# A change to a kernel

A Trainium2 kernel in raw Bass for eight cores. Each change is traced through the code before it is run; then its result is given, and at the end why.

## The reference

~~~python
import numpy as np
import jax
import jax.numpy as jnp
def _softmax(x, axis=-1):
    return jax.nn.softmax(x, axis=axis)
def _gelu(x):
    return jax.nn.gelu(x, approximate=True)
def _silu(x):
    return jax.nn.silu(x)
def _sigmoid(x):
    return jax.nn.sigmoid(x)
def _layernorm(x, axis=-1, eps=1e-5):
    m = jnp.mean(x, axis=axis, keepdims=True)
    v = jnp.var(x, axis=axis, keepdims=True)
    return (x - m) / jnp.sqrt(v + eps)
def _scatter_add(tgt, idx, src, axis=0):
    return tgt.at[idx].add(src)
def _segment_sum(src, seg, n):
    return jax.ops.segment_sum(src, seg, n)
kernel_name = 'mk_seq_postln_d1_jaxref_1024_3ed59e'
def setup_inputs(seed: int = 0):
    np.random.seed(seed)
    _w = jnp.asarray
    def _L0_attn_setup():
        import jax, jax.numpy as jnp
        import numpy as np
        import math
        D_MODEL = 1024
        N_HEADS = 16
        HEAD_DIM = D_MODEL // N_HEADS
        ROT_DIM = min(32, D_MODEL // 4)
        def _xavier(key, fan_in, fan_out):
            lim = math.sqrt(6.0 / (fan_in + fan_out))
            return jax.random.uniform(key, (fan_in, fan_out), jnp.float32, -lim, lim)
        key = jax.random.key(seed)
        ks = jax.random.split(key, 6)
        x = jax.random.normal(ks[0], (2, 2048, D_MODEL), jnp.float32)
        Wq = _xavier(ks[1], D_MODEL, D_MODEL)
        Wk = _xavier(ks[2], D_MODEL, D_MODEL)
        Wv = _xavier(ks[3], D_MODEL, D_MODEL)
        Wr = _xavier(ks[4], D_MODEL, N_HEADS * ROT_DIM)
        Wo = _xavier(ks[5], D_MODEL, D_MODEL)
        z = jnp.zeros((D_MODEL,), jnp.float32)
        zr = jnp.zeros((N_HEADS * ROT_DIM,), jnp.float32)
        return {'x': x, 'Wq': Wq, 'bq': z, 'Wk': Wk, 'bk': z, 'Wv': Wv, 'bv': z, 'Wr': Wr, 'br': zr, 'Wo': Wo, 'bo': z}
    _L0_attn_in = _L0_attn_setup()
    def _L0_ffn_setup():
        import jax, jax.numpy as jnp
        import numpy as np
        B, S, D, O, E, K = (4, 2048, 1024, 1024, 8, 2)
        key = jax.random.key(seed)
        ks = jax.random.split(key, 5)
        scale_in = 1.0 / np.sqrt(D)
        x = jax.random.normal(ks[0], (B, S, D), dtype=jnp.float32)
        gate_w = jax.random.uniform(ks[1], (E, D), jnp.float32, -scale_in, scale_in)
        gate_b = jax.random.uniform(ks[2], (E,), jnp.float32, -scale_in, scale_in)
        expert_w = jax.random.uniform(ks[3], (E, D, O), jnp.float32, -scale_in, scale_in)
        expert_b = jax.random.uniform(ks[4], (E, O), jnp.float32, -scale_in, scale_in)
        return {'x': x, 'gate_w': gate_w, 'gate_b': gate_b, 'expert_w': expert_w, 'expert_b': expert_b}
    _L0_ffn_in = _L0_ffn_setup()
    _d = {
        "L0_attn_x": _L0_attn_in["x"],
        "L0_attn_Wq": _L0_attn_in["Wq"],
        "L0_attn_bq": _L0_attn_in["bq"],
        "L0_attn_Wk": _L0_attn_in["Wk"],
        "L0_attn_bk": _L0_attn_in["bk"],
        "L0_attn_Wv": _L0_attn_in["Wv"],
        "L0_attn_bv": _L0_attn_in["bv"],
        "L0_attn_Wr": _L0_attn_in["Wr"],
        "L0_attn_br": _L0_attn_in["br"],
        "L0_attn_Wo": _L0_attn_in["Wo"],
        "L0_attn_bo": _L0_attn_in["bo"],
        "L0_ffn_gate_w": _L0_ffn_in["gate_w"],
        "L0_ffn_gate_b": _L0_ffn_in["gate_b"],
        "L0_ffn_expert_w": _L0_ffn_in["expert_w"],
        "L0_ffn_expert_b": _L0_ffn_in["expert_b"],
    }
    _x0 = _d["L0_attn_x"]
    _d["L0_attn_x"] = jax.random.normal(jax.random.fold_in(jax.random.key(seed), 1), (4, 4096, 1024), dtype=_x0.dtype)
    del _x0
    return _d
def reference(L0_attn_x, L0_attn_Wq, L0_attn_bq, L0_attn_Wk, L0_attn_bk, L0_attn_Wv, L0_attn_bv, L0_attn_Wr, L0_attn_br, L0_attn_Wo, L0_attn_bo, L0_ffn_gate_w, L0_ffn_gate_b, L0_ffn_expert_w, L0_ffn_expert_b):
    def _L0_attn_ref(x, Wq, bq, Wk, bk, Wv, bv, Wr, br, Wo, bo):
        import jax, jax.numpy as jnp
        import numpy as np
        import math
        D_MODEL = 1024
        N_HEADS = 16
        HEAD_DIM = D_MODEL // N_HEADS
        ROT_DIM = min(32, D_MODEL // 4)
        def _xavier(key, fan_in, fan_out):
            lim = math.sqrt(6.0 / (fan_in + fan_out))
            return jax.random.uniform(key, (fan_in, fan_out), jnp.float32, -lim, lim)
        B, S, _ = x.shape
        H, Dh, Dr = (N_HEADS, HEAD_DIM, ROT_DIM)
        q = (x @ Wq + bq).reshape(B, S, H, Dh)
        k = (x @ Wk + bk).reshape(B, S, H, Dh)
        v = (x @ Wv + bv).reshape(B, S, H, Dh)
        r = (x @ Wr + br).reshape(B, S, H, Dr)
        q = jnp.concatenate([q, r], axis=-1)
        k = jnp.concatenate([k, r], axis=-1)
        scale = 1.0 / math.sqrt(Dh + Dr)
        scores = jnp.einsum('bqhd,bkhd->bhqk', q * scale, k)
        attn = jax.nn.softmax(scores, axis=-1)
        out = jnp.einsum('bhqk,bkhd->bqhd', attn, v).reshape(B, S, H * Dh)
        return out @ Wo + bo
    def _L0_ffn_ref(x, gate_w, gate_b, expert_w, expert_b):
        import jax, jax.numpy as jnp
        import numpy as np
        B, S, D, O, E, K = (4, 2048, 1024, 1024, 8, 2)
        logits = jnp.einsum('bsd,ed->bse', x, gate_w) + gate_b
        if K < E:
            topv, topi = jax.lax.top_k(logits, K)
            keep = jax.nn.one_hot(topi, E, dtype=jnp.float32).sum(axis=-2)
            logits = jnp.where(keep > 0, logits, -jnp.inf)
        gate_score = jax.nn.softmax(logits, axis=-1)
        expert_out = jnp.einsum('bsd,edo->bseo', x, expert_w) + expert_b
        out = jnp.einsum('bseo,bse->bso', expert_out, gate_score)
        return out
    x = L0_attn_x
    x = _layernorm(x + _L0_attn_ref(x, L0_attn_Wq, L0_attn_bq, L0_attn_Wk, L0_attn_bk, L0_attn_Wv, L0_attn_bv, L0_attn_Wr, L0_attn_br, L0_attn_Wo, L0_attn_bo), axis=-1)
    x = _layernorm(x + _L0_ffn_ref(x, L0_ffn_gate_w, L0_ffn_gate_b, L0_ffn_expert_w, L0_ffn_expert_b), axis=-1)
    return x
~~~

## The kernel

This version passes the check below. Parts that the changes do not touch are left out, as marked.

~~~python
import math
import numpy as np
from contextlib import ExitStack
import concourse.bass as bass
import concourse.mybir as mybir
from concourse.bass_utils import run_bass_kernel_spmd
F32 = mybir.dt.float32
BF16 = mybir.dt.bfloat16
U32 = mybir.dt.uint32
AF = mybir.ActivationFunctionType
ALU = mybir.AluOpType
AX = mybir.AxisListType
B, S, D = 4, 4096, 1024
H, DH, DR = 16, 64, 32
DC = DH + DR
SCALE = 1.0 / math.sqrt(DC)
E = 8
SQ = S // 2
NKV = S // 512
NQ = SQ // 512
NKC = S // 128
NTC = SQ // 128
# ... lines 23 to 29 stand in the diff
                          ("wqkvr", [28, 128, D]), ("wo", [D, D]), ("gw_fm", [128, 64]), ("gb", [E]),
                          ("ew", [E, D, D]), ("eb", [E, D]),
                          ("b_fm", [128, 28]), ("bo", [D]),
                          ("ident", [128, 128]), ("cst", [128, NCST])):
        t[name] = nc.dram_tensor(name, shape, F32, kind="ExternalInput")
    t["out"] = nc.dram_tensor("out", [SQ, D], F32, kind="ExternalOutput")
    t["ks"] = nc.dram_tensor("ks", [D, 2 * S], BF16)
    t["rs"] = nc.dram_tensor("rs", [H * DR, 2 * S], BF16)
    t["qs"] = nc.dram_tensor("qs", [D, 2 * SQ], BF16)
    t["nk"] = nc.dram_tensor("nk", [H, 2 * S], BF16)
    t["nq"] = nc.dram_tensor("nq", [H, 2 * SQ], BF16)
# ... lines 41 to 47 stand in the diff
        self.nc, self.st = nc, st
    def sb(self, name, shape, dt=F32):
        return self.st.enter_context(self.nc.sbuf_tensor(name, shape, dt))
    def ps(self, name, shape):
        return self.st.enter_context(self.nc.psum_tensor(name, shape, F32))
    def sem(self, name):
        return self.st.enter_context(self.nc.semaphore(name))
def consts(nc, g):
    m = Mem(nc, g)
    return {"id": m.sb("id_sb", [128, 128]), "idb": m.sb("idb", [128, 128], BF16),
            "onesb": m.sb("onesb", [128, 128], BF16), "b_fm": m.sb("b_fm_sb", [128, 28]),
            "c1024": m.sb("c1024", [128, 1]), "ceps": m.sb("ceps", [128, 1]),
            "czero": m.sb("czero", [128, 1]), "cn30": m.sb("cn30", [128, 1])}
def phase1(nc, t, c, ao, kqv0, s_vst, s_head0):
# ... lines 62 to 65 left out
    with ExitStack() as st:
# ... lines 67 to 98 left out
        s_w = [m.sem("s_w0"), m.sem("s_w1")]
# ... lines 100 to 423 left out
def phase2(nc, t, c, ao, kqv0, s_wo, s_vst, s_head0):
# ... lines 425 to 429 left out
    with ExitStack() as st:
# ... lines 431 to 446 left out
        with nc.Block() as blk:
# ... lines 448 to 533 left out
            def _(e):
                def normalise(bi):
# ... lines 536 to 541 left out
                    t3 = tot[:, :].rearrange("p (q d) -> p q d", q=8, d=DH)
                    e.tensor_add(t3, o3[:, :, 0:DH], o3[:, :, DH + 1:VW]).then_inc(s2nr, 1)
# ... lines 544 to 546 left out
                    e.tensor_mul(dst[:, :, hh * DH:hh * DH + DH], t3, r3).then_inc(s2no, 1)
                for it in range(0, NIT, 2):
# ... lines 549 to 557 left out
                                     p_h[n % NP][:, :]).then_inc(s2p, 1)
                    if it % NKC == LAG and it > NKC:
# ... lines 560 to 574 stand in the diff
        wf = wring[:, 10240:24576].bitcast(F32)
        xq = [wf[:, i * D:(i + 1) * D] for i in range(2)]
# ... lines 577 to 587 stand in the diff
        gb_b = m.sb("gb_b", [128, 8])
        st3 = [m.sb(f"st3{i}", [128, 8]) for i in range(2)]
        lg = m.sb("lg", [128, 128])
        r1 = m.sb("r1", [128, 128])
        r2 = m.sb("r2", [128, 128])
        oh1 = m.sb("oh1", [128, 128])
        oh2 = m.sb("oh2", [128, 128])
        mb = m.sb("mb", [128, 128], BF16)
# ... lines 596 to 603 stand in the diff
        rowf = m.sb("rowf", [128, 32])
# ... lines 605 to 616 stand in the diff
        def inner(x, n, k):
# ... lines 618 to 627 stand in the diff
        s_xb, s_ta, s_ah, s_al, s_y, s_s1 = (m.sem("s_xb"), m.sem("s_ta"), m.sem("s_ah"), m.sem("s_al"),
                                             m.sem("s_y"), m.sem("s_s1"))
# ... lines 630 to 632 left out
        s_hp, s_lp, s_hth, s_htl, s_lgm, s_lg = (m.sem("s_hp"), m.sem("s_lp"), m.sem("s_hth"),
                                                 m.sem("s_htl"), m.sem("s_lgm"), m.sem("s_lg"))
# ... lines 635 to 648 stand in the diff
            m.sem("s_co"))
        s_cd = [m.sem(f"s_cd{i}") for i in range(8)]
# ... lines 651 to 657 stand in the diff
                e.dma_start(cst[:, :], t["cst"][:, :]).then_inc(s_cst, 16)
# ... lines 659 to 666 stand in the diff
                    e.dma_start(xq[tc % 2], t["x_q"][tc * 128:(tc + 1) * 128, :]).then_inc(s_xq[tc % 2], 16)
                    if tc >= 1:
                        e.wait_ge(s_lo, tc)
                        e.dma_start(t["h1s"][(tc - 1) * 128:tc * 128, :],
                                    xrow[(tc - 1) % 2][:, :]).then_inc(s_hd[(tc - 1) % 2], 16)
# ... lines 672 to 677 stand in the diff
                for i in range(8):
# ... lines 679 to 718 stand in the diff
                        e.wait_ge(s_cb, 2 * (tc - 7))
                    for (k, dst) in ((0, y1), (1, y2)):
                        e.indirect_dma_start(dst[tc % 8], None, t["ysc"][:, :],
                                             bass.IndirectOffsetOnAxis(
                                                 ap=slot_i[:, 2 * tc + k:2 * tc + k + 1], axis=0)
                                             ).then_inc(s_yg[tc % 8], 16)
            @blk.tensor
            def _(e):
# ... lines 727 to 738 left out
                def split_product(out, lhs_h, lhs_l, rhs_h, rhs_l):
                    for j in range(8):
                        e.matmul(out, lhs_h(j), rhs_h(j), start=(j == 0), stop=False)
                        e.matmul(out, lhs_h(j), rhs_l(j), start=False, stop=False)
                        mm = e.matmul(out, lhs_l(j), rhs_h(j), start=False, stop=(j == 7))
                    return mm
                def project(tc):
                    for ot in range(2):
# ... lines 747 to 753 left out
                        split_product(bk[2 + slot % 3][:, :],
                                      lambda j: a[:, j * 128:j * 128 + 128],
                                      lambda j: a[:, D + j * 128:D + j * 128 + 128],
                                      lambda j: wo(ot, 0, j), lambda j: wo(ot, 1, j)).then_inc(s_y, 1)
                def h1_transposes(tc):
                    e.wait_ge(s_lo, tc + 1)
                    for (hl, sem, done) in ((0, s_hp, s_hth), (1, s_lp, s_htl)):
# ... lines 761 to 768 left out
                def logits(tc):
# ... lines 770 to 773 left out
                    else:
                        e.wait_ge(s_gwl, 1)
# ... lines 776 to 801 left out
                e.wait_ge(s_tri, 1)
                e.wait_ge(s_lg, NTC)
                e.matmul(bk[7][:, 0:128], triu[:, :], mb[:, :], start=True, stop=False, skip_group_check=True)
                for tc in range(NTC):
                    mm = e.matmul(t3(bk[7][:, (tc + 1) * 8:136], NTC - tc), c["onesb"][:, :],
                                  outer(mb[:, tc * 8:tc * 8 + 8], NTC - tc, 8), start=False,
                                  stop=(tc == NTC - 1), skip_group_check=True)
                mm.then_inc(s_rk, 1)
                for k in range(32):
                    if k % 16 == 0:
                        e.wait_ge(s_ab, 4 * (k // 16 + 1))
# ... lines 813 to 868 stand in the diff
                    for half in range(2):
                        e.wait_ge(s_ta, 2 * tc + half + 1)
                        if tc >= 2:
                            e.wait_ge(s_y, 2 * (tc - 1))
                        e.copy(aT[tc % 2][:, half * 512:half * 512 + 512], bk[half][:, :]).then_inc(s_ah, 1)
                def h1_hi(tc):
# ... lines 875 to 878 left out
                    e.copy(xrow[tc % 2][:, 0:D], ao[:, tc * D:(tc + 1) * D]).then_inc(s_hi, 1)
                def h1T_hi(tc):
# ... lines 881 to 883 left out
                    e.copy(hT[tc % 2][:, 0:D], bk[5][:, :].bitcast(BF16)).then_inc(s_hth, 1)
                e.wait_ge(s_cst, 48)
                e.copy(gw_h[:, :], gw_f[:, :]).then_inc(s_gwh, 1)
                attn_hi(0)
                for tc in range(NTC):
# ... lines 889 to 895 left out
                    e.activation(sq3, s1b[tc % 2], AF.Square, accum_out=st3[tc % 2][:, 2:3]).then_inc(s_sq, 1)
                    e.wait_ge(s_rc, tc + 1)
                    e.activation(st3[tc % 2][:, 7:8], st3[tc % 2][:, 6:7], AF.Sqrt).then_inc(s_sd, 1)
                    h1_hi(tc)
# ... lines 900 to 938 stand in the diff
            @blk.vector
            def _(e):
# ... lines 941 to 946 left out
                def h1T_lo(tc):
# ... lines 948 to 950 left out
                    e.tensor_copy(hT[tc % 2][:, D:2 * D], bk[6][:, :].bitcast(BF16)).then_inc(s_htl, 1)
                def logits_out(tc):
                    e.wait_ge(s_lgm, tc + 1)
                    e.tensor_add(lg[:, tc * 8:tc * 8 + 8], bk[7][:, 0:8], gb_b[:, :]).then_inc(s_lg, 1)
                def stats(sv, s_step, n):
                    e.tensor_scalar(sv[:, 3:4], sv[:, 0:1], sv[:, 1:2], c["c1024"][:, :], op0=ALU.add,
                                    op1=ALU.mult).then_inc(s_step, 1)
# ... lines 958 to 966 left out
                e.wait_ge(s_gwh, 1)
                e.tensor_sub(gw_l[:, :], gw_f[:, :], gw_h[:, :]).then_inc(s_gwl, 1)
# ... lines 969 to 972 left out
                e.tensor_add(bo_b[:, 512:1024], bo_b[:, 512:1024], bk[3][:, :]).then_inc(s_bw, 1)
                for tc in range(NTC):
# ... lines 975 to 994 left out
                    e.tensor_scalar(ao[:, tc * D:(tc + 1) * D], s1b[tc % 2], sv[:, 3:4], sv[:, 7:8],
                                    op0=ALU.subtract, op1=ALU.mult).then_inc(s_h1, 1)
                    e.wait_ge(s_h1, tc + 1)
                    e.wait_ge(s_hi, tc + 1)
                    e.tensor_sub(xrow[tc % 2][:, D:2 * D], ao[:, tc * D:(tc + 1) * D],
                                 xrow[tc % 2][:, 0:D]).then_inc(s_lo, 1)
# ... lines 1001 to 1004 left out
                e.wait_ge(s_lg, NTC)
                e.wait_ge(s_cst, 48)
                e.tensor_reduce(m1, t3(lg[:, :]), AX.X, ALU.max).then_inc(s_rt, 1)
                e.wait_ge(s_rt, 1)
                e.tensor_tensor(t3(r1[:, :]), t3(lg[:, :]), inner(m1, 16, 8), ALU.is_equal).then_inc(s_rt, 1)
                e.wait_ge(s_rt, 2)
                e.tensor_tensor(t3(r2[:, :]), t3(r1[:, :]), outer(W8, 16, 8), ALU.mult).then_inc(s_rt, 1)
                e.wait_ge(s_rt, 3)
                e.tensor_reduce(c1, t3(r2[:, :]), AX.X, ALU.max).then_inc(s_rt, 1)
                e.wait_ge(s_rt, 4)
                e.tensor_tensor(t3(oh1[:, :]), t3(r2[:, :]), inner(c1, 16, 8), ALU.is_equal).then_inc(s_rt, 1)
                e.wait_ge(s_rt, 5)
                e.scalar_tensor_tensor(r1[:, :], oh1[:, :], c["cn30"][:, :], lg[:, :], op0=ALU.mult,
                                       op1=ALU.add).then_inc(s_rt, 1)
                e.wait_ge(s_rt, 6)
                e.tensor_reduce(m2, t3(r1[:, :]), AX.X, ALU.max).then_inc(s_rt, 1)
                e.wait_ge(s_rt, 7)
                e.tensor_tensor(t3(r2[:, :]), t3(r1[:, :]), inner(m2, 16, 8), ALU.is_equal).then_inc(s_rt, 1)
                e.wait_ge(s_rt, 8)
                e.tensor_tensor(t3(r1[:, :]), t3(r2[:, :]), outer(W8, 16, 8), ALU.mult).then_inc(s_rt, 1)
                e.wait_ge(s_rt, 9)
                e.tensor_reduce(c1, t3(r1[:, :]), AX.X, ALU.max).then_inc(s_rt, 1)
                e.wait_ge(s_rt, 10)
                e.tensor_tensor(t3(oh2[:, :]), t3(r1[:, :]), inner(c1, 16, 8), ALU.is_equal).then_inc(s_rt, 1)
                e.wait_ge(s_rt, 11)
                e.tensor_add(mb[:, :], oh1[:, :], oh2[:, :]).then_inc(s_mb, 1)
                e.tensor_sub(dm, m2, m1).then_inc(s_gd, 1)
                e.wait_ge(s_rk, 1)
# ... lines 1033 to 1074 stand in the diff
                    e.tensor_tensor(amat[:, k, :], outer(IO, 16, 128), inner(rowf[:, k], 16, 128),
                                    ALU.is_equal).then_inc(s_ab, 1)
                    e.tensor_tensor(b[:, :, 0:NCOL], outer(IO[:, 0:NCOL], 16, NCOL), inner(colf[:, k], 16, NCOL),
                                    ALU.is_equal).then_inc(s_ab, 1)
                    e.wait_ge(s_ab, 4 * h + 2)
                    e.tensor_scalar(b[:, :, NCOL:2 * NCOL], b[:, :, 0:NCOL], PI, None,
                                    op0=ALU.mult).then_inc(s_ab, 1)
                    e.wait_ge(s_ab, 4 * h + 3)
                    e.tensor_tensor(b[:, :, 0:NCOL], b[:, :, 0:NCOL], inner(TCV[:, k], 16, NCOL),
                                    ALU.mult).then_inc(s_ab, 1)
# ... lines 1085 to 1137 stand in the diff
                    e.scalar_tensor_tensor(y1[p], y1[p], g1[:, tc:tc + 1], ao[:, tc * D:(tc + 1) * D],
                                           op0=ALU.mult, op1=ALU.add).then_inc(s_ca, 1)
                    e.wait_ge(s_ca, tc + 1)
                    for ot in range(2):
                        o = slice(ot * 512, ot * 512 + 512)
# ... lines 1143 to 1149 stand in the diff
                    if tc + 1 < NTC:
                        combine(tc + 1)
# ... lines 1152 to 1155 left out
                    e.tensor_scalar(y1[p], y1[p], sv[:, 3:4], sv[:, 7:8], op0=ALU.subtract,
                                    op1=ALU.mult).then_inc(s_co, 1)
def build():
    nc = bass.Bass("TRN2", target_bir_lowering=False)
    t = declare(nc)
    with ExitStack() as g:
        c = consts(nc, g)
        with ExitStack() as p:
            m = Mem(nc, p)
            ao = m.sb("ao", [128, NTC * D])
            kqv0 = m.sb("kqv0", [128, KQV], BF16)
            s_vst, s_head0, s_wo = m.sem("s_vst"), m.sem("s_head0"), m.sem("s_wo")
            phase1(nc, t, c, ao, kqv0, s_vst, s_head0)
            phase2(nc, t, c, ao, kqv0, s_wo, s_vst, s_head0)
            phase34(nc, t, c, ao, kqv0, s_wo)
# ... lines 1171 to 1182 stand in the diff
          for (k, v) in inputs.items() if k != "L0_attn_x"}
    ident = np.eye(128, dtype=np.float32)
    b_fm = np.ascontiguousarray(np.concatenate(
        [ws["L0_attn_" + n].reshape(-1, 128).T for n in ("bk", "bq", "bv", "br")], axis=1))
    gw_fm = np.ascontiguousarray(ws["L0_ffn_gate_w"].reshape(E, 8, 128).transpose(2, 1, 0).reshape(128, 64))
    cst = constants()
# ... lines 1189 to 1191 left out
    for core in range(8):
        b, half = core // 2, core % 2
        own = xs[b, half * SQ:(half + 1) * SQ]
# ... lines 1195 to 1210 left out
~~~

## The check

Each version is built for the chip and then run in the instruction-level simulator with its race detector on. The run must end, and the outputs must be finite and agree with the reference within bounds. A version can fail by a data race, a semaphore race, a deadlock, NaN or inf, wrong values, a read of memory that it has not written, or a refusal by the build. The simulator fills memory that was never written with NaN and refuses most reads of bytes that still belong to an earlier tile.

## Change 1, to the kernel above

~~~diff
--- before.py
+++ after.py
@@ -23,7 +23,8 @@
 VW = 2 * DH + 1
 VL = NKC * VW
 KQV = 2 * S + 2 * SQ + VL
-NCST = 257
+NCST = 330
+NT = 39
 def declare(nc):
     t = {}
     for (name, shape) in (("xt", [NKV, 128, 8 * 512]), ("x_q", [SQ, D]),
@@ -41,7 +42,7 @@
     t["vscr"] = nc.dram_tensor("vscr", [128, H, VL], BF16)
     t["wsp"] = [nc.dram_tensor(f"wsp{i}", [(E + 1) * 128, 8 * D], BF16) for i in range(2)]
     t["h1s"] = nc.dram_tensor("h1s", [SQ, 2 * D], BF16)
-    t["ysc"] = nc.dram_tensor("ysc", [46 * 128, D], F32)
+    t["ysc"] = nc.dram_tensor("ysc", [NT * 128, D], F32)
     return t
 class Mem:
     def __init__(self, nc, st):
@@ -560,15 +561,13 @@
                         normalise(it // NKC - 1)
                 normalise(H * NB - 1)
 def phase34(nc, t, c, ao, kqv0, s_wo):
-    NT = 23
-    NCOL = 2 * NT
-    NH = 2 * NT
+    NCOL = NT
     with ExitStack() as st:
         m = Mem(nc, st)
         cst = m.sb("cst_sb", [128, NCST])
         triu = m.sb("triu", [128, 128], BF16)
-        wring = m.sb("wring", [128, 3 * 8192], BF16)
-        whalf = [kqv0[:, 0:8192], kqv0[:, 8192:16384]] + [wring[:, i * 8192:(i + 1) * 8192] for i in range(3)]
+        wring = m.sb("wring", [128, 4 * 8192], BF16)
+        whalf = [kqv0[:, 0:8192], kqv0[:, 8192:16384]] + [wring[:, i * 8192:(i + 1) * 8192] for i in range(4)]
         aT = [wring[:, i * 2048:(i + 1) * 2048] for i in range(2)]
         hT = [wring[:, 4096 + i * 2048:4096 + (i + 1) * 2048] for i in range(2)]
         bv_h, bv_l = wring[:, 8192:9216], wring[:, 9216:10240]
@@ -577,11 +576,12 @@
         s1b = [wf[:, (2 + i) * D:(3 + i) * D] for i in range(2)]
         sq3 = wf[:, 4 * D:5 * D]
         bo_b = wf[:, 5 * D:6 * D]
-        xrow = [m.sb(f"xrow{i}", [128, 2 * D], BF16) for i in range(3)]
-        xT = [m.sb(f"xT{i}", [128, 4 * D], BF16) for i in range(2)]
-        ysb = [m.sb(f"ysb{i}", [128, D]) for i in range(3)]
-        eb_h = m.sb("eb_h", [128, D], BF16)
-        eb_l = m.sb("eb_l", [128, D], BF16)
+        xrow = [m.sb(f"xrow{i}", [128, 2 * D], BF16) for i in range(2)]
+        xT2 = m.sb("xT", [128, 4 * D], BF16)
+        xT = [xT2[:, i * 2 * D:(i + 1) * 2 * D] for i in range(2)]
+        ysb2 = m.sb("ysb", [128, 2 * D])
+        ysb = [ysb2[:, i * D:(i + 1) * D] for i in range(2)]
+        ebt = [m.sb(f"ebt{i}", [128, D]) for i in range(3)]
         gw_h = m.sb("gw_h", [128, 64], BF16)
         gw_l = m.sb("gw_l", [128, 64], BF16)
         gw_f = m.sb("gw_f", [128, 64])
@@ -596,8 +596,12 @@
         rk = m.sb("rk", [128, 136])
         mx = m.sb("mx", [128, 64])
         ex = m.sb("ex", [128, 32])
-        wcmp = m.sb("wcmp", [128, NT * 7])
+        wcmp = m.sb("wcmp", [128, 42 * 7])
+        wexp = m.sb("wexp", [128, 42])
+        wsame = m.sb("wsame", [128, NT])
+        wrow = m.sb("wrow", [128, NT])
         widx = m.sb("widx", [128, NT], U32)
+        eidx = m.sb("eidx", [128, NT], U32)
         slots = m.sb("slots", [128, 32])
         slot_i = m.sb("slot_i", [128, 32], U32)
         colf = m.sb("colf", [128, 32])
@@ -605,12 +609,8 @@
         tokf = m.sb("tokf", [128, NCOL])
         tok_i = m.sb("tok_i", [128, NCOL], U32)
         gts = m.sb("gts", [128, 48])
-        gT_h = m.sb("gT_h", [128, 128], BF16)
-        gT_l = m.sb("gT_l", [128, 128], BF16)
-        gm_h = [m.sb(f"gm_h{i}", [128, 128], BF16) for i in range(2)]
-        gm_l = [m.sb(f"gm_l{i}", [128, 128], BF16) for i in range(2)]
-        amat = xT[0][:, :].rearrange("p (k r) -> p k r", k=32, r=128)
-        bmat = xT[1][:, 0:32 * 2 * NCOL].rearrange("p (k r) -> p k r", k=32, r=2 * NCOL)
+        amat = xT2[:, :].rearrange("p (k r) -> p k r", k=32, r=128)
+        bmat = ysb2[:, :].bitcast(BF16)[:, 0:32 * 2 * NCOL].rearrange("p (k r) -> p k r", k=32, r=2 * NCOL)
         bk = [m.ps(f"bank{i}", [128, 512]) for i in range(8)]
         def t3(x, n=16):
             return x.rearrange("p (t e) -> p t e", t=n)
@@ -618,10 +618,12 @@
             return x.rearrange("p (t o) -> p t o", t=n, o=1).to_broadcast([128, n, k])
         def outer(x, n, k):
             return x.rearrange("p (o e) -> p o e", o=1, e=k).to_broadcast([128, n, k])
-        IO, W8, J256, LT = cst[:, 0:128], cst[:, 128:136], cst[:, 136:144], cst[:, 144:208]
-        PI, TCV, RM = cst[:, 208:209], cst[:, 209:241], cst[:, 241:257]
-        s_cst, s_tri, s_ebd = m.sem("s_cst"), m.sem("s_tri"), m.sem("s_ebd")
-        s_gwh, s_gwl, s_ebh, s_ebl = m.sem("s_gwh"), m.sem("s_gwl"), m.sem("s_ebh"), m.sem("s_ebl")
+        IO, W8, J128, LT = cst[:, 0:128], cst[:, 128:136], cst[:, 136:152], cst[:, 152:216]
+        IOX, OWN, PI, TCV = cst[:, 216:258], cst[:, 258:297], cst[:, 297:298], cst[:, 298:330]
+        def tile_of(i):
+            return i % 3 * 13 + i // 3
+        s_cst, s_tri = m.sem("s_cst"), m.sem("s_tri")
+        s_gwh, s_gwl = m.sem("s_gwh"), m.sem("s_gwl")
         s_bo, s_bvh, s_bvl, s_bm, s_bw = (m.sem("s_bo"), m.sem("s_bvh"), m.sem("s_bvl"), m.sem("s_bm"),
                                           m.sem("s_bw"))
         s_xq = [m.sem("s_xq0"), m.sem("s_xq1")]
@@ -635,14 +637,14 @@
         s_rt, s_mb, s_rk, s_wx, s_sl, s_ab, s_tb, s_tok = (
             m.sem("s_rt"), m.sem("s_mb"), m.sem("s_rk"), m.sem("s_wx"), m.sem("s_sl"), m.sem("s_ab"),
             m.sem("s_tb"), m.sem("s_tok"))
-        s_gd, s_gx, s_g, s_gt, s_gth, s_gtl, s_gm = (
-            m.sem("s_gd"), m.sem("s_gx"), m.sem("s_g"), m.sem("s_gt"), m.sem("s_gth"), m.sem("s_gtl"),
-            m.sem("s_gm"))
-        s_xr = [m.sem(f"s_xr{i}") for i in range(3)]
-        s_w = [m.sem(f"s_w{i}") for i in range(5)]
+        s_gd, s_gx, s_g = m.sem("s_gd"), m.sem("s_gx"), m.sem("s_g")
+        s_xr = [m.sem(f"s_xr{i}") for i in range(2)]
+        s_pre = m.sem("s_pre")
+        s_w = [m.sem(f"s_w{i}") for i in range(6)]
+        s_eb = [m.sem(f"s_eb{i}") for i in range(3)]
         s_xp, s_lq, s_xth, s_xtl = m.sem("s_xp"), m.sem("s_lq"), m.sem("s_xth"), m.sem("s_xtl")
-        s_ym, s_ye, s_bb, s_hb = m.sem("s_ym"), m.sem("s_ye"), m.sem("s_bb"), m.sem("s_hb")
-        s_yd = [m.sem(f"s_yd{i}") for i in range(3)]
+        s_ym, s_ye = m.sem("s_ym"), m.sem("s_ye")
+        s_yd = [m.sem(f"s_yd{i}") for i in range(2)]
         s_yg = [m.sem(f"s_yg{i}") for i in range(8)]
         s_ca, s_cb, s_cq, s_cl, s_cr, s_cs, s_co = (
             m.sem("s_ca"), m.sem("s_cb"), m.sem("s_cq"), m.sem("s_cl"), m.sem("s_cr"), m.sem("s_cs"),
@@ -651,7 +653,7 @@
         y1 = [kqv0[:, i * 2048:(i + 1) * 2048].bitcast(F32) for i in range(8)]
         y2 = [wring[:, i * 2048:(i + 1) * 2048].bitcast(F32) for i in range(8)]
         def y_landed(n):
-            return 16 * (n // 3 + 1)
+            return 16 * (n // 2 + 1)
         with nc.Block() as blk:
             @blk.sync
             def _(e):
@@ -659,8 +661,6 @@
                 e.dma_start(gw_f[:, :], t["gw_fm"][:, :]).then_inc(s_cst, 16)
                 e.dma_start(gb_b[:, :], t["gb"][None, :].to_broadcast([128, 8])).then_inc(s_cst, 16)
                 e.dma_start(bo_b, t["bo"][None, :].to_broadcast([128, D])).then_inc(s_bo, 16)
-                e.dma_start(ysb[0][:, :], bass.AP(t["eb"], 0, [[0, 16], [D, 8], [1, D]])
-                            ).then_inc(s_ebd, 16)
                 for tc in range(NTC):
                     if tc >= 2:
                         e.wait_ge(s_s1, 2 * (tc - 1))
@@ -672,6 +672,14 @@
                 e.wait_ge(s_lo, NTC)
                 e.dma_start(t["h1s"][(NTC - 1) * 128:NTC * 128, :],
                             xrow[(NTC - 1) % 2][:, :]).then_inc(s_hd[(NTC - 1) % 2], 16)
+                e.wait_ge(s_y, 2 * NTC)
+                for ot in range(2):
+                    e.dma_start(whalf[ot], t["wsp"][ot][0:128, :]).then_inc(s_pre, 16)
+                e.dma_start(ebt[0][:, :], t["eb"][0:1, :].to_broadcast([128, D])).then_inc(s_pre, 16)
+                for i in range(NT):
+                    j = tile_of(i)
+                    e.wait_ge(s_ye, 2 * i + 2)
+                    e.dma_start(t["ysc"][j * 128:(j + 1) * 128, :], ysb[i % 2]).then_inc(s_yd[i % 2], 16)
                 for tc in range(NTC):
                     e.wait_ge(s_co, tc + 1)
                     e.dma_start(t["out"][tc * 128:(tc + 1) * 128, :], y1[tc % 8]).then_inc(s_cd[tc % 8], 16)
@@ -679,40 +687,60 @@
                     e.wait_ge(s_cd[i], 32)
             @blk.gpsimd
             def _(e):
-                def weight_half(h):
-                    if h == 0:
-                        e.wait_ge(s_wx, 1)
-                    if h >= 5:
-                        e.wait_ge(s_ym, 2 * (h - 5) + 2)
-                    e.indirect_dma_start(whalf[h % 5], None, t["wsp"][h % 2][:, :],
-                                         bass.IndirectOffsetOnAxis(ap=widx[:, h // 2:h // 2 + 1], axis=0)
-                                         ).then_inc(s_w[h % 5], 16)
+                wlast, elast = e.to_reg(E * 128 - 1), e.to_reg(E - 1)
+                def weight_half(i, ot):
+                    j = tile_of(i)
+                    e.indirect_dma_start(whalf[2 * (i % 3) + ot], None, t["wsp"][ot][:, :],
+                                         bass.IndirectOffsetOnAxis(ap=widx[:, j:j + 1], axis=0),
+                                         bounds_check=wlast, oob_is_err=False
+                                         ).then_inc(s_w[2 * (i % 3) + ot], 16)
+                def bias_rows(i):
+                    j = tile_of(i)
+                    e.indirect_dma_start(ebt[i % 3][:, :], None, t["eb"][:, :],
+                                         bass.IndirectOffsetOnAxis(ap=eidx[:, j:j + 1], axis=0),
+                                         bounds_check=elast, oob_is_err=False
+                                         ).then_inc(s_eb[i % 3], 16)
+                def token_rows(n):
+                    j = tile_of(n)
+                    e.indirect_dma_start(xrow[n % 2][:, :], None, t["h1s"][:, :],
+                                         bass.IndirectOffsetOnAxis(ap=tok_i[:, j:j + 1], axis=0)
+                                         ).then_inc(s_xr[n % 2], 16)
                 e.tensor_copy(t3(bv_h, 8), inner(c["b_fm"][:, 16:24], 8, 128)).then_inc(s_bvh, 1)
                 e.wait_ge(s_bvh, 1)
                 e.tensor_sub(t3(bv_l, 8), inner(c["b_fm"][:, 16:24], 8, 128), t3(bv_h, 8)).then_inc(s_bvl, 1)
                 e.wait_ge(s_cst, 48)
                 e.tensor_scalar(triu[:, :], IO, PI, None, op0=ALU.is_gt).then_inc(s_tri, 1)
-                e.wait_ge(s_ebd, 16)
-                e.tensor_copy(eb_h[:, :], ysb[0][:, :]).then_inc(s_ebh, 1)
-                e.wait_ge(s_ebh, 1)
-                e.tensor_sub(eb_l[:, :], ysb[0][:, :], eb_h[:, :]).then_inc(s_ebl, 1)
                 e.wait_ge(s_bw, 1)
                 for tc in range(NTC):
                     e.wait_ge(s_xq[tc % 2], 16 * (tc // 2 + 1))
                     e.tensor_add(xq[tc % 2], xq[tc % 2], bo_b).then_inc(s_xb, 1)
+                e.wait_ge(s_wx, 2)
+                for i in (1, 2):
+                    weight_half(i, 0)
+                    weight_half(i, 1)
+                    bias_rows(i)
                 e.wait_ge(s_hd[0], 16 * (NTC // 2))
                 e.wait_ge(s_hd[1], 16 * (NTC // 2))
                 e.wait_ge(s_tok, 1)
-                for n in range(NCOL):
-                    if n >= 3:
-                        e.wait_ge(s_lq, n - 2)
-                    e.indirect_dma_start(xrow[n % 3][:, :], None, t["h1s"][:, :],
-                                         bass.IndirectOffsetOnAxis(ap=tok_i[:, n:n + 1], axis=0)
-                                         ).then_inc(s_xr[n % 3], 16)
-                    for h in range(2, 5) if n == 2 else [n] if n != 3 and n != 4 else []:
-                        weight_half(h)
-                for n in range(NCOL - 3, NCOL):
-                    e.wait_ge(s_yd[n % 3], y_landed(n))
+                token_rows(0)
+                token_rows(1)
+                e.wait_ge(s_pre, 48)
+                weight_half(0, 0)
+                weight_half(0, 1)
+                bias_rows(0)
+                for i in range(NT):
+                    if i + 2 < NT:
+                        e.wait_ge(s_lq, i + 1)
+                        token_rows(i + 2)
+                    if i + 3 < NT:
+                        e.wait_ge(s_ym, 2 * i + 1)
+                        weight_half(i + 3, 0)
+                        e.wait_ge(s_ym, 2 * i + 2)
+                        weight_half(i + 3, 1)
+                        e.wait_ge(s_ye, 2 * i + 2)
+                        bias_rows(i + 3)
+                for n in range(NT - 2, NT):
+                    e.wait_ge(s_yd[n % 2], y_landed(n))
                 for tc in range(NTC):
                     if tc >= 8:
                         e.wait_ge(s_cd[tc % 8], 16)
@@ -813,56 +841,37 @@
                     mm = e.matmul(bk[6][:, 0:2 * NCOL], amat[:, k, :], bmat[:, k, :],
                                   start=(k == 0), stop=(k == 31))
                 mm.then_inc(s_tb, 1)
-                e.wait_ge(s_g, 1)
-                e.transpose(bk[7][:, 256:384], r2[:, :], c["id"][:, :]).then_inc(s_gt, 1)
-                def gather_transposes(n):
-                    e.wait_ge(s_xr[n % 3], 16 * (n // 3 + 1))
+                def gather_transposes(i):
+                    e.wait_ge(s_xr[i % 2], 16 * (i // 2 + 1))
                     for (hl, sem, done) in ((0, s_xp, s_xth), (1, s_lq, s_xtl)):
-                        if n >= 2:
-                            e.wait_ge(done, n - 1)
-                        elif n == 1 and hl == 1:
-                            e.wait_ge(s_gtl, 1)
-                        out = bk[4 + 2 * hl + n % 2][:, :].bitcast(BF16)
+                        if i >= 2:
+                            e.wait_ge(done, i - 1)
+                        out = bk[4 + 2 * hl + i % 2][:, :].bitcast(BF16)
                         for j in range(8):
                             o = hl * D + j * 128
                             tp = e.transpose(out[:, j * 128:j * 128 + 128],
-                                             xrow[n % 3][:, o:o + 128], c["idb"][:, :])
+                                             xrow[i % 2][:, o:o + 128], c["idb"][:, :])
                         tp.then_inc(sem, 1)
-                def expert_bias(tc, ot):
-                    e.wait_ge(s_gm, 2 * tc + 2)
-                    if 2 * tc + ot >= 1:
-                        e.wait_ge(s_hb, 2 * tc + ot)
-                    o = slice(ot * 512, ot * 512 + 512)
-                    e.matmul(bk[3][:, :], gm_h[tc % 2][:, :], eb_h[:, o], start=True, stop=False)
-                    e.matmul(bk[3][:, :], gm_h[tc % 2][:, :], eb_l[:, o], start=False, stop=False)
-                    e.matmul(bk[3][:, :], gm_l[tc % 2][:, :], eb_h[:, o], start=False,
-                             stop=True).then_inc(s_bb, 1)
                 e.wait_ge(s_tok, 1)
                 gather_transposes(0)
-                gather_transposes(1)
-                e.wait_ge(s_ebl, 1)
                 for i in range(NT):
+                    x = xT[i % 2]
                     for ot in range(2):
-                        h = 2 * i + ot
-                        e.wait_ge(s_w[h % 5], 16 * (h // 5 + 1))
-                        w = whalf[h % 5]
-                        for s in range(2):
-                            q = 4 * i + 2 * ot + s
-                            e.wait_ge(s_xtl, 2 * i + s + 1)
-                            e.wait_ge(s_xth, 2 * i + s + 1)
-                            if q >= 3:
-                                e.wait_ge(s_ye, q - 2)
-                            x = xT[i % 2]
-                            split_product(bk[q % 3][:, :],
-                                          lambda j: x[:, s * 2048 + j * 128:s * 2048 + j * 128 + 128],
-                                          lambda j: x[:, s * 2048 + D + j * 128:s * 2048 + D + j * 128 + 128],
-                                          lambda j: w[:, j * 1024:j * 1024 + 512],
-                                          lambda j: w[:, j * 1024 + 512:j * 1024 + 1024]
-                                          ).then_inc(s_ym, 1)
-                        if i + 1 < NT:
-                            gather_transposes(2 * i + 2 + ot)
-                        if i < NTC:
-                            expert_bias(i, ot)
+                        q, hb = 2 * i + ot, 2 * (i % 3) + ot
+                        e.wait_ge(s_w[hb], 16 * (i // 3 + 1))
+                        w = whalf[hb]
+                        if ot == 0:
+                            e.wait_ge(s_xtl, i + 1)
+                            e.wait_ge(s_xth, i + 1)
+                        if q >= 4:
+                            e.wait_ge(s_ye, q - 3)
+                        split_product(bk[q % 4][:, :],
+                                      lambda j: x[:, j * 128:j * 128 + 128],
+                                      lambda j: x[:, D + j * 128:D + j * 128 + 128],
+                                      lambda j: w[:, j * 1024:j * 1024 + 512],
+                                      lambda j: w[:, j * 1024 + 512:j * 1024 + 1024]).then_inc(s_ym, 1)
+                        if ot == 0 and i + 1 < NT:
+                            gather_transposes(i + 1)
             @blk.scalar
             def _(e):
                 def attn_hi(tc):
@@ -900,39 +909,16 @@
                 h1T_hi(NTC - 1)
                 e.wait_ge(s_gd, 1)
                 e.activation(ex[:, 0:16], mx[:, 48:64], AF.Exp).then_inc(s_gx, 1)
-                e.wait_ge(s_gt, 1)
-                e.copy(gT_h[:, :], bk[7][:, 256:384]).then_inc(s_gth, 1)
-                def x_hi(n):
-                    e.wait_ge(s_xp, n + 1)
-                    if n >= 4:
-                        e.wait_ge(s_ym, 4 * (n // 2 - 1) if n % 2 == 1 else 4 * (n // 2 - 2) + 3)
-                    o = n % 2 * 2048
-                    e.copy(xT[n // 2 % 2][:, o:o + D], bk[4 + n % 2][:, :].bitcast(BF16)).then_inc(s_xth, 1)
-                def y_out(i, ot, s):
-                    q, n = 4 * i + 2 * ot + s, 2 * i + s
-                    e.wait_ge(s_ym, q + 1)
-                    if ot == 0 and n >= 3:
-                        e.wait_ge(s_yd[n % 3], y_landed(n - 3))
-                    if q == 0:
-                        e.wait_ge(s_ebl, 1)
-                    e.copy(ysb[n % 3][:, ot * 512:ot * 512 + 512], bk[q % 3][:, :]).then_inc(s_ye, 1)
-                    if ot == 1:
-                        e.wait_ge(s_ye, q + 1)
-                        e.dma_start(t["ysc"][n * 128:(n + 1) * 128, :], ysb[n % 3][:, :]
-                                    ).then_inc(s_yd[n % 3], 16)
-                x_hi(0)
-                x_hi(1)
                 for i in range(NT):
-                    for ot in range(2):
-                        y_out(i, ot, 0)
-                        y_out(i, ot, 1)
-                        if i + 1 < NT:
-                            x_hi(2 * i + 2 + ot)
+                    e.wait_ge(s_xp, i + 1)
+                    if i >= 2:
+                        e.wait_ge(s_ym, 2 * i - 2)
+                    e.copy(xT[i % 2][:, 0:D], bk[4 + i % 2][:, :].bitcast(BF16)).then_inc(s_xth, 1)
                 for tc in range(NTC):
                     e.wait_ge(s_cb, 2 * tc + 2)
                     if tc >= 1:
                         e.wait_ge(s_cq, tc)
-                    e.activation(ysb[0][:, :], y1[tc % 8], AF.Square,
+                    e.activation(ysb[0], y1[tc % 8], AF.Square,
                                  accum_out=st3[tc % 2][:, 2:3]).then_inc(s_cq, 1)
                     e.wait_ge(s_cr, tc + 1)
                     e.activation(st3[tc % 2][:, 7:8], st3[tc % 2][:, 6:7], AF.Sqrt).then_inc(s_cs, 1)
@@ -1033,42 +1019,49 @@
                 e.tensor_copy(rk[:, :], bk[7][:, 0:136]).then_inc(s_rt, 1)
                 e.wait_ge(s_rt, 12)
                 cnt, nt_, fst, end = rk[:, 128:136], ex[:, 16:24], ex[:, 24:32], gts[:, 40:48]
-                e.tensor_tensor(t3(r1[:, 0:64], 8), inner(cnt, 8, 8), outer(J256, 8, 8),
+                e.tensor_tensor(t3(r1[:, :], 8), inner(cnt, 8, 16), outer(J128, 8, 16),
                                 ALU.is_gt).then_inc(s_rt, 1)
                 e.wait_ge(s_rt, 13)
-                e.tensor_reduce(nt_, t3(r1[:, 0:64], 8), AX.X, ALU.add).then_inc(s_rt, 1)
+                e.tensor_reduce(nt_, t3(r1[:, :], 8), AX.X, ALU.add).then_inc(s_rt, 1)
                 e.wait_ge(s_rt, 14)
-                e.tensor_tensor(t3(r1[:, 64:128], 8), outer(nt_, 8, 8), t3(LT, 8), ALU.mult).then_inc(s_rt, 1)
+                e.tensor_tensor(t3(r2[:, 0:64], 8), outer(nt_, 8, 8), t3(LT, 8), ALU.mult).then_inc(s_rt, 1)
                 e.wait_ge(s_rt, 15)
-                e.tensor_reduce(fst, t3(r1[:, 64:128], 8), AX.X, ALU.add).then_inc(s_rt, 1)
+                e.tensor_reduce(fst, t3(r2[:, 0:64], 8), AX.X, ALU.add).then_inc(s_rt, 1)
                 e.wait_ge(s_rt, 16)
                 e.tensor_add(end, fst, nt_).then_inc(s_rt, 1)
                 e.wait_ge(s_rt, 17)
-                e.tensor_tensor(t3(wcmp[:, :], NT), outer(end[:, 0:7], NT, 7), inner(IO[:, 0:NT], NT, 7),
+                e.tensor_tensor(t3(wcmp[:, :], 42), outer(end[:, 0:7], 42, 7), inner(IOX, 42, 7),
                                 ALU.is_le).then_inc(s_rt, 1)
                 e.wait_ge(s_rt, 18)
-                e.tensor_reduce(tokf[:, 0:NT], t3(wcmp[:, :], NT), AX.X, ALU.add).then_inc(s_rt, 1)
+                e.tensor_reduce(wexp[:, :], t3(wcmp[:, :], 42), AX.X, ALU.add).then_inc(s_rt, 1)
                 e.wait_ge(s_rt, 19)
-                e.tensor_scalar(widx[:, :], tokf[:, 0:NT], 128.0, PI, op0=ALU.mult, op1=ALU.add).then_inc(s_wx, 1)
-                e.scalar_tensor_tensor(t3(lg[:, :]), outer(fst, 16, 8), 256.0, t3(rk[:, 0:128]),
+                cur, prev = t3(wexp[:, :], 3)[:, :, 1:14], t3(wexp[:, :], 3)[:, :, 0:13]
+                e.tensor_tensor(t3(wsame[:, :], 3), cur, prev, ALU.is_equal).then_inc(s_rt, 1)
+                e.tensor_scalar(t3(wrow[:, :], 3), cur, 128.0, PI, op0=ALU.mult, op1=ALU.add).then_inc(s_rt, 1)
+                e.wait_ge(s_rt, 21)
+                e.tensor_mul(wsame[:, :], wsame[:, :], OWN).then_inc(s_rt, 1)
+                e.wait_ge(s_rt, 22)
+                e.tensor_add(widx[:, :], wrow[:, :], wsame[:, :]).then_inc(s_wx, 1)
+                e.tensor_add(t3(eidx[:, :], 3), cur, t3(wsame[:, :], 3)).then_inc(s_wx, 1)
+                e.scalar_tensor_tensor(t3(lg[:, :]), outer(fst, 16, 8), 128.0, t3(rk[:, 0:128]),
                                        op0=ALU.mult, op1=ALU.add).then_inc(s_rt, 1)
-                e.wait_ge(s_rt, 20)
+                e.wait_ge(s_rt, 23)
                 sl3 = t3(slots[:, :])
                 e.tensor_mul(r1[:, :], lg[:, :], oh1[:, :]).then_inc(s_rt, 1)
                 e.tensor_mul(r2[:, :], lg[:, :], oh2[:, :]).then_inc(s_rt, 1)
-                e.wait_ge(s_rt, 22)
+                e.wait_ge(s_rt, 25)
                 e.tensor_reduce(sl3[:, :, 0:1], t3(r1[:, :]), AX.X, ALU.add).then_inc(s_rt, 1)
                 e.tensor_reduce(sl3[:, :, 1:2], t3(r2[:, :]), AX.X, ALU.add).then_inc(s_rt, 1)
-                e.wait_ge(s_rt, 24)
+                e.wait_ge(s_rt, 27)
                 e.tensor_scalar(colf[:, :], slots[:, :], 1.0 / 128.0, -0.498, op0=ALU.mult,
                                 op1=ALU.add).then_inc(s_rt, 1)
-                e.wait_ge(s_rt, 25)
+                e.wait_ge(s_rt, 28)
                 e.tensor_scalar(colf[:, :], colf[:, :], 12582912.0, -12582912.0, op0=ALU.add,
                                 op1=ALU.add).then_inc(s_rt, 1)
-                e.wait_ge(s_rt, 26)
+                e.wait_ge(s_rt, 29)
                 e.scalar_tensor_tensor(rowf[:, :], colf[:, :], -128.0, slots[:, :], op0=ALU.mult,
                                        op1=ALU.add).then_inc(s_rt, 1)
-                e.wait_ge(s_rt, 27)
+                e.wait_ge(s_rt, 30)
                 for h in range(2):
                     k = slice(16 * h, 16 * h + 16)
                     b = bmat[:, k, :]
@@ -1085,53 +1078,35 @@
                 e.tensor_copy(slot_i[:, :], slots[:, :]).then_inc(s_sl, 1)
                 e.wait_ge(s_tb, 1)
                 e.tensor_copy(tokf[:, :], bk[6][:, NCOL:2 * NCOL]).then_inc(s_rt, 1)
-                e.wait_ge(s_rt, 28)
+                e.wait_ge(s_rt, 31)
                 e.scalar_tensor_tensor(tok_i[:, :], bk[6][:, 0:NCOL], 128.0, tokf[:, :], op0=ALU.mult,
                                        op1=ALU.add).then_inc(s_tok, 1)
                 g1, g2, den = gts[:, 0:16], gts[:, 16:32], mx[:, 32:48]
                 e.wait_ge(s_gx, 1)
                 e.tensor_scalar(den, ex[:, 0:16], 1.0, None, op0=ALU.add).then_inc(s_rt, 1)
-                e.wait_ge(s_rt, 29)
+                e.wait_ge(s_rt, 32)
                 e.reciprocal(g1, den).then_inc(s_rt, 1)
-                e.wait_ge(s_rt, 30)
-                e.tensor_mul(g2, g1, ex[:, 0:16]).then_inc(s_rt, 1)
-                e.tensor_tensor(t3(r1[:, :]), t3(oh1[:, :]), inner(g1, 16, 8), ALU.mult).then_inc(s_rt, 1)
-                e.wait_ge(s_rt, 32)
-                e.tensor_tensor(t3(oh2[:, :]), t3(oh2[:, :]), inner(g2, 16, 8), ALU.mult).then_inc(s_rt, 1)
                 e.wait_ge(s_rt, 33)
-                e.tensor_add(r2[:, :], r1[:, :], oh2[:, :]).then_inc(s_g, 1)
-                def x_lo(n):
-                    e.wait_ge(s_lq, n + 1)
-                    if n >= 4:
-                        e.wait_ge(s_ym, 4 * (n // 2 - 1) if n % 2 == 1 else 4 * (n // 2 - 2) + 3)
-                    o = n % 2 * 2048 + D
-                    e.tensor_copy(xT[n // 2 % 2][:, o:o + D], bk[6 + n % 2][:, :].bitcast(BF16)
-                                  ).then_inc(s_xtl, 1)
-                def gate_rows(tc):
-                    if tc >= 2:
-                        e.wait_ge(s_bb, 2 * (tc - 1))
-                    e.tensor_scalar(gm_h[tc % 2][:, :], gT_h[:, :], RM[:, tc:tc + 1], None,
-                                    op0=ALU.mult).then_inc(s_gm, 1)
-                    e.tensor_scalar(gm_l[tc % 2][:, :], gT_l[:, :], RM[:, tc:tc + 1], None,
-                                    op0=ALU.mult).then_inc(s_gm, 1)
-                def bias_in(tc, ot):
-                    e.wait_ge(s_bb, 2 * tc + ot + 1)
-                    a = ao[:, tc * D + ot * 512:tc * D + ot * 512 + 512]
-                    e.tensor_add(a, bk[3][:, :], a).then_inc(s_hb, 1)
-                e.wait_ge(s_gth, 1)
-                e.tensor_sub(gT_l[:, :], bk[7][:, 256:384], gT_h[:, :]).then_inc(s_gtl, 1)
+                e.tensor_mul(g2, g1, ex[:, 0:16]).then_inc(s_g, 1)
+                def x_lo(i):
+                    e.wait_ge(s_lq, i + 1)
+                    if i >= 2:
+                        e.wait_ge(s_ym, 2 * i - 2)
+                    e.tensor_copy(xT[i % 2][:, D:2 * D], bk[6 + i % 2][:, :].bitcast(BF16)).then_inc(s_xtl, 1)
+                def y_out(i, ot):
+                    q, o = 2 * i + ot, slice(ot * 512, ot * 512 + 512)
+                    e.wait_ge(s_ym, q + 1)
+                    if ot == 0:
+                        e.wait_ge(s_eb[i % 3], 16 * (i // 3 + 1))
+                        if i >= 2:
+                            e.wait_ge(s_yd[i % 2], y_landed(i - 2))
+                    e.tensor_add(ysb[i % 2][:, o], bk[q % 4][:, :], ebt[i % 3][:, o]).then_inc(s_ye, 1)
                 x_lo(0)
-                e.wait_ge(s_gtl, 1)
-                gate_rows(0)
-                x_lo(1)
                 for i in range(NT):
-                    if i + 1 < NTC:
-                        gate_rows(i + 1)
-                    for ot in range(2):
-                        if i + 1 < NT:
-                            x_lo(2 * i + 2 + ot)
-                        if i < NTC:
-                            bias_in(i, ot)
+                    y_out(i, 0)
+                    if i + 1 < NT:
+                        x_lo(i + 1)
+                    y_out(i, 1)
                 def combine(tc):
                     sv, p = st3[tc % 2], tc % 8
                     e.wait_ge(s_yg[p], 32 * (tc // 8 + 1))
@@ -1143,7 +1118,7 @@
                         e.scalar_tensor_tensor(y1[p][:, o], y2[p][:, o], g2[:, tc:tc + 1], y1[p][:, o],
                                                op0=ALU.mult, op1=ALU.add,
                                                accum_out=sv[:, ot:ot + 1]).then_inc(s_cb, 1)
-                e.wait_ge(s_hb, 2 * NTC)
+                e.wait_ge(s_g, 1)
                 combine(0)
                 for tc in range(NTC):
                     sv, p = st3[tc % 2], tc % 8
@@ -1171,12 +1146,13 @@
     return nc
 def constants():
     p = np.arange(128, dtype=np.float32)[:, None]
-    rows = [np.arange(128), 8 - np.arange(8), 256 * np.arange(8),
-            np.tril(np.ones((8, 8)), -1).reshape(-1)]
+    ahead = np.concatenate([np.arange(13 * k - 1, 13 * k + 13) for k in range(3)])
+    own = np.where(np.isin(np.arange(NT), (13, 26)), 0, 4096)
+    rows = [np.arange(128), 8 - np.arange(8), 128 * np.arange(16),
+            np.tril(np.ones((8, 8)), -1).reshape(-1), ahead, own]
     left = np.concatenate([np.broadcast_to(r, (128, len(r))) for r in rows], axis=1)
     tcv = np.broadcast_to(np.repeat(np.arange(16), 2), (128, 32))
-    own = (np.arange(128)[:, None] // 8 == np.arange(16)[None, :])
-    return np.ascontiguousarray(np.concatenate([left, p, tcv, own], axis=1).astype(np.float32))
+    return np.ascontiguousarray(np.concatenate([left, p, tcv], axis=1).astype(np.float32))
 def kernel(**inputs):
     xs = np.ascontiguousarray(np.asarray(inputs["L0_attn_x"], dtype=np.float32))
     ws = {k: np.ascontiguousarray(np.asarray(v, dtype=np.float32))
~~~

### Trace

1. Diff in order.
   - `NCST` 330, `NT` 39, `ysc` 39*128 rows.
   - `NCOL = NT`; `wring` has 4 halves (6 with kqv0).
   - `xrow`, `ysb` have two slots; `xT2` and `ysb2` are single tensors; `ebt` x3 replaces `eb_h/eb_l`.
   - New `wexp`, `wsame`, `wrow`, `eidx`; gate-transpose tensors go. `amat` lies on `xT2`, `bmat` on `ysb2`.
   - Constants are re-sliced; semaphores `s_pre`, `s_eb` are new.
   - Sync preloads expert 0 and stores `ysc`.
   - GpSimd gathers use `bounds_check`.
   - PE makes one 128-row tile per `i`, banks `q % 4`, transposes in banks 4 to 7.
   - Scalar keeps hi copies; vector adds bias and evacuates.
   - Routing counts and `constants()` change.

2. Tile count. Each core routes 2048*2 = 4096 rows, 32 full tiles plus at most 7 partial ones: 39. `J128` has 16 thresholds, 0..1920, so a count of 2048 gives 16 tiles. Largest slot is 4991, inside `ysc`. Empty tail tiles get expert 7 and token 0, all finite.

3. Constant columns. 128+8+16+64 = 216, `ahead` 42 to 258, `own` 39 to 297, `p` at 297, `tcv` 298:330. All slices match.

4. Skipped loads. `tile_of`: i=0,1,2 give 0,13,26; i=3 gives 1; i=38 gives 2*13+12 = 38. Slot `i % 3` thus holds consecutive tiles. `ahead` is -1..12, 12..25, 25..38, so `prev` is tile j-1. Could the first tile of a slot be skipped with nothing there? `OWN` is 0 at 13 and 26, forcing a load. Tile 0 has prev = 0 ends <= -1 = expert 0, and is skipped only if it is expert 0, which `t["wsp"][ot][0:128, :]` and `eb[0:1]` preload. If expert 0 is empty, cur is not 0 and the load happens. Valid rows reach 7*128+127 = 1023 = `wlast`; a skipped one is at least 4096. Bias: valid to 7 = `elast`. Every partition skips or none does.

5. Vector counts. r1 13, nt 14, r2 15, fst 16, end 17, wcmp 18, wexp 19; `wsame` and `wrow` 21; mul 22, waited before `widx` and `eidx` (s_wx 2); lg 23, muls 25, reduces 27, colf 28 and 29, rowf 30, tokf 31, den 32, reciprocal 33. Each printed wait equals the count before its consumer. `s_g` is waited before combine reads g2.

6. Space, in bytes per partition.
   - Constants 1152, ao 65536, kqv0 16416*2 = 32832: 99520.
   - cst 1320, triu 256, wring 65536, xrow 8192, xT 8192, ysb 8192, ebt 12288: 103976.
   - gw 512, gb_b and st3 96, five [128,128] fp32 2560, mb 256, rk 544, mx and ex 384: 108328.
   - wcmp 1176, wexp 168, wsame, wrow, widx, eidx 624, slots, slot_i, colf, rowf 512, tokf, tok_i 312, gts 192: 111312.
   - Total 210832. The Trainium skill's SBUF page gives 224 minus 16 KiB, about 208 KiB. That leaves about 2,000; rounding of small tensors costs a few hundred. It fits, narrowly. Semaphores fall in number by 6.

7. Old bytes under the new gathers. Does the gather for i=1,2 into `wring` meet phase 3 users? `s_wx` 2 follows `s_lg` NTC, so aT, hT, xq, s1b, sq3 and bo_b are finished: logits follow the h1 chain, which follows the Squares and the `s_xb` adds. The fourth wring half has no earlier alias. The preload into kqv0 waits `s_y >= 2*NTC`, all 32 projection groups. Where `wo` lives is left out, but its last readers are those groups.

8. Preload against gather 0. GpSimd waits `s_pre` 48, the full total of three DMAs, then gathers into whalf[0], whalf[1], ebt[0]. PE waits `s_w[0]`, `s_w[1]` at 16 and vector `s_eb[0]` at 16, so even skipped bytes are ordered through GpSimd.

9. Token rows. GpSimd waits `s_hd` 128 each (8 stores per parity) and `s_tok`. Rows 0 and 1 go to xrow[0], xrow[1]. `token_rows(i+2)` waits `s_lq >= i+1`; the lo transposes are last and PE completes in order. Trip 20: row 22 goes to slot 0 after transposes of 20. `s_xr[0]` is waited at 16*(20//2+1) = 176. No two DMAs in flight share one of these semaphores.

10. Weights. Tile i+3 half 0 waits `s_ym >= 2i+1`, half 1 `2i+2`, bias `s_ye >= 2i+2`: exactly the last reader of each slot. PE for i=36 waits `s_w` 16*13 = 208, thirteen gathers on slot 0. Closed for i=37 and 38 too.

11. Routing aliases. amat is 32*128 = 4096 bf16 = xT2; bmat is 32*78 = 2496 of 4096. xT is first written after `s_xp` 1, whose transposes follow the `s_tb` matmuls and `s_tok`. ysb is first written by vector after `s_tb`. Nothing loads ysb[0] before bmat now.

12. PSUM. Lo transposes of tile 0 write bank 6 after `s_tok`, when vector has read both halves. Bank 7 was read into `rk` far earlier. Transpose i>=2 waits copy i-2 on `s_xth` and `s_xtl`. Products use banks 0 to 3; q=4 waits `s_ye` 1, q=77 waits 74. Banks 0 to 4 were last read by vector before `s_lg`; bank 5 by scalar before dependent PE work. No bank is shared by two engines.

13. xT and ysb reuse. Both xT copies for i wait `s_ym >= 2i-2`, all of tile i-2. y_out(2) waits `s_yd[0]` 16; y_out(38) waits 304, nineteen stores. Sync waits `s_ye` 2i+2. The add has one PSUM input with fp32 SBUF bias and output, legal on VectorE.

14. Could the cross waits close a cycle? Vector runs y_out(i,0), x_lo(i+1), y_out(i,1). PE runs product (i,0), transposes i+1, product (i,1). Transposes i+1 need row i+1, issued by GpSimd in trip i-1, and copies i-1, already made. GpSimd trip i-1 ends on `s_ye` 2i, met before y_out(i,0). Last trip: no transposes, gathers stop, y_out(38,1) gives 78, sync stores. No cycle.

15. End. GpSimd waits `s_yd[1]` 304 and `s_yd[0]` 320: 19 and 20 stores, all of `ysc`. y1 and y2 overwrite weight slots only after all products. Scalar's Square into ysb[0] follows `s_cb`, hence those stores. Each y row holds its bias, and g1+g2 = 1 weights it as the reference does; `ao` keeps h1 unaltered.

16. Weighing. No fault is found. The riskiest new access is tile 0 through a bounds-skipped gather over the preload, closed by `e.wait_ge(s_pre, 48)` before `weight_half(0, 0)`. The remaining doubts are the margin of about 2,000 bytes and the builder's handling of `to_reg` and `bounds_check`, on which the Trainium skill does not say. The forecast is a pass.

Verdict before the run: it passes the check (chance of passing: 84 in 100).

### Result

The version passed the check.

## Why change 1 passed

A near version produced NaN or inf:

~~~text
NonfiniteError: ebt0 has 44096 nan elements, 67.28515625%
~~~

From that version to this one:

~~~diff
--- before.py
+++ after.py
@@ -676,4 +676,5 @@
                 for ot in range(2):
                     e.dma_start(whalf[ot], t["wsp"][ot][0:128, :]).then_inc(s_pre, 16)
+                e.dma_start(ebt[0][:, :], t["eb"][0:1, :].to_broadcast([128, D])).then_inc(s_pre, 16)
                 for i in range(NT):
                     j = tile_of(i)
@@ -724,5 +725,5 @@
                 token_rows(0)
                 token_rows(1)
-                e.wait_ge(s_pre, 32)
+                e.wait_ge(s_pre, 48)
                 weight_half(0, 0)
                 weight_half(0, 1)
~~~

The fragile place is tile 0's bias. `ahead` starts at -1, so the expert before tile 0 counts as 0. When expert 0 owns tile 0, `wsame` is 1 and `OWN` is 4096 there. `eidx` then exceeds `elast`, and `bounds_check=elast, oob_is_err=False` writes nothing into `ebt[0]`, while `y_out(0, 0)` still runs once `s_eb[0]` reaches 16. The bytes must come from elsewhere: `e.dma_start(ebt[0][:, :], t["eb"][0:1, :].to_broadcast([128, D])).then_inc(s_pre, 16)`, ordered before the gather by `e.wait_ge(s_pre, 48)`. The rule comes from the code: a row may be skipped only if its slot already holds the same expert. Slots 1 and 2 start at tiles 13 and 26, where `OWN` is 0, so they always load.

The near version preloaded only the two weight halves and waited for 32. Its message names `ebt0`. 44096 is 67.28515625% of 65536, which is 128 x 512, one `ot` half as read by `tensor_add`. The finite remainder is likely data that earlier phases left in those bytes. The weights had their preload in both versions. With the added DMA the version passed in the simulator; a chip was not run.

The trace in hindsight. The forecast was right. Step 4 decided it, naming `eb[0:1]` as the source of the skipped bias; step 8 closed the ordering.

Step 2 is false in "32 full tiles plus at most 7 partial ones": the maximum is 31 full and 8 partial, still 39. Step 12 is false in "No bank is shared by two engines": banks 0 to 3 are written by the tensor engine and read by vector, ordered by `s_ym` and `s_ye`.

Steps 7 and 12 lean partly on left-out lines for the earlier phase's readers. The pass settles that the build accepts the space and the `to_reg` bounds, and that a skipped gather still lets its waiters proceed in the simulator.

To carry over. When a change skips a reload because the slot should already hold the same data, check each slot's first use for every buffer that follows the skip: it needs a forced load, or a preload ordered before the skipped gather.
